# Opening credit on the per-slot store semaphores `s_xout`, with every wait on them rebased

A Trainium2 kernel in raw Bass, reviewed for correctness before it was run.

## The reference

~~~python
import numpy as np
import jax
import jax.numpy as jnp
def _softmax(x, axis=-1):
    return jax.nn.softmax(x, axis=axis)
def _gelu(x):
    return jax.nn.gelu(x, approximate=True)
def _silu(x):
    return jax.nn.silu(x)
def _sigmoid(x):
    return jax.nn.sigmoid(x)
def _layernorm(x, axis=-1, eps=1e-05):
    m = jnp.mean(x, axis=axis, keepdims=True)
    v = jnp.var(x, axis=axis, keepdims=True)
    return (x - m) / jnp.sqrt(v + eps)
def _scatter_add(tgt, idx, src, axis=0):
    return tgt.at[idx].add(src)
def _segment_sum(src, seg, n):
    return jax.ops.segment_sum(src, seg, n)
kernel_name = 'mk_gnn_resnorm_d4_gnn_r32_e68bb9'
def setup_inputs(seed: int=0):
    np.random.seed(seed)
    _w = jnp.asarray
    def _rec_inputs():
        import jax
        import jax.numpy as jnp
        _gk = jax.random.key(seed)
        x = -0.000125 + 0.9999 * jax.random.normal(jax.random.fold_in(_gk, 1), (2048, 512), jnp.float32)
        _s = jax.random.randint(jax.random.fold_in(_gk, 2), (16384,), 0, 2048, jnp.int32)
        _d = jax.random.randint(jax.random.fold_in(_gk, 3), (16384,), 0, 2048, jnp.int32)
        _loop = jnp.arange(2048, dtype=jnp.int32)
        src = jnp.concatenate([_s, _d, _loop])
        dst = jnp.concatenate([_d, _s, _loop])
        _o = jnp.argsort(dst, stable=True)
        src = src[_o]
        dst = dst[_o]
        edge_attr_64 = 0.000189758 + 1.00013 * jax.random.normal(jax.random.fold_in(_gk, 13), (34816, 64), jnp.float32)
        edge_weight = jax.random.uniform(jax.random.fold_in(_gk, 15), (34816,), jnp.float32, 0.0, 0.999999)
        return (x, src, dst, edge_attr_64, edge_weight)
    x, src, dst, edge_attr_64, edge_weight = _rec_inputs()
    def _L0_gnn_setup():
        import jax, jax.numpy as jnp
        import numpy as np
        N = 2048
        D = 512
        E = 16384
        T = 5
        BETA = 0.5
        EPS_ORTHO = 1e-05
        EPS_BN = 1e-05
        def ortho_trans(we):
            Zc = we - jnp.mean(we, axis=-1, keepdims=True)
            S = Zc @ Zc.T + EPS_ORTHO * jnp.eye(D, dtype=we.dtype)
            norm_S = jnp.sqrt(jnp.sum(S * S))
            S = S / norm_S
            B = jnp.eye(D, dtype=we.dtype)
            for _ in range(T):
                B3 = B @ B @ B
                B = 1.5 * B - 0.5 * (B3 @ S)
            return B @ Zc / jnp.sqrt(norm_S)
        key = jax.random.key(seed)
        ks = jax.random.split(key, 6)
        stdv = 1.0 / np.sqrt(D)
        return {'x': jax.random.normal(ks[0], (N, D), dtype=jnp.float32), 'edge_src': jax.random.randint(ks[1], (E,), 0, N, dtype=jnp.int32), 'edge_dst': jax.random.randint(ks[2], (E,), 0, N, dtype=jnp.int32), 'edge_val': jax.random.uniform(ks[3], (E,), dtype=jnp.float32), 'weight': jax.random.uniform(ks[4], (D, D), dtype=jnp.float32, minval=-stdv, maxval=stdv), 'self_weight': jax.random.uniform(ks[5], (D, D), dtype=jnp.float32, minval=-stdv, maxval=stdv), 'bn_gamma': jnp.ones((D,), dtype=jnp.float32), 'bn_beta': jnp.zeros((D,), dtype=jnp.float32)}
    _L0_gnn_all = _L0_gnn_setup()
    _L0_gnn_in = {k: v for k, v in _L0_gnn_all.items() if k in ('weight', 'self_weight', 'bn_gamma', 'bn_beta')}
    del _L0_gnn_all
    def _L1_gnn_setup():
        import jax, jax.numpy as jnp
        import numpy as np
        N, D, E = (50000, 512, 12500)
        EPS = 1e-05
        SLOPE = 0.01
        key = jax.random.key(seed)
        k1, k2, k3, k4 = jax.random.split(key, 4)
        x = jax.random.normal(k1, (N, D), dtype=jnp.float32)
        edge_index = jax.random.randint(k2, (2, E), 0, N, dtype=jnp.int64)
        s = 1.0 / np.sqrt(D)
        W_l = jax.random.normal(k3, (D, D), dtype=jnp.float32) * s
        b_l = jnp.zeros((D,), dtype=jnp.float32)
        W_r = jax.random.normal(k4, (D, D), dtype=jnp.float32) * s
        gamma = jnp.ones((D,), dtype=jnp.float32)
        beta = jnp.zeros((D,), dtype=jnp.float32)
        return {'x': x, 'edge_index': edge_index, 'W_l': W_l, 'b_l': b_l, 'W_r': W_r, 'gamma': gamma, 'beta': beta}
    _L1_gnn_all = _L1_gnn_setup()
    _L1_gnn_in = {k: v for k, v in _L1_gnn_all.items() if k in ('W_l', 'b_l', 'W_r', 'gamma', 'beta')}
    del _L1_gnn_all
    def _L2_gnn_setup():
        import jax, jax.numpy as jnp
        import numpy as np
        N_NODES = 50000
        N_EDGES = 25000
        NODE_IN = 512
        EDGE_IN = 64
        HID = 1024
        key = jax.random.key(seed)
        ks = jax.random.split(key, 6)
        x = jax.random.normal(ks[0], (N_NODES, NODE_IN), dtype=jnp.float32)
        edge_index = jax.random.randint(ks[1], (2, N_EDGES), 0, N_NODES, dtype=jnp.int64)
        edge_attr = jax.random.normal(ks[2], (N_EDGES, EDGE_IN), dtype=jnp.float32)
        u = jnp.zeros((1, 16), dtype=jnp.float32)
        batch = jnp.zeros((N_NODES,), dtype=jnp.int64)
        s1 = 1.0 / np.sqrt(NODE_IN + EDGE_IN)
        s2 = 1.0 / np.sqrt(HID)
        W1 = jax.random.normal(ks[3], (NODE_IN + EDGE_IN, HID), dtype=jnp.float32) * s1
        b1 = jnp.zeros((HID,), dtype=jnp.float32)
        W2 = jax.random.normal(ks[4], (HID, NODE_IN), dtype=jnp.float32) * s2
        b2 = jnp.zeros((NODE_IN,), dtype=jnp.float32)
        return {'x': x, 'edge_index': edge_index, 'edge_attr': edge_attr, 'u': u, 'batch': batch, 'W1': W1, 'b1': b1, 'W2': W2, 'b2': b2}
    _L2_gnn_all = _L2_gnn_setup()
    _L2_gnn_in = {k: v for k, v in _L2_gnn_all.items() if k in ('u', 'W1', 'b1', 'W2', 'b2')}
    del _L2_gnn_all
    def _L3_gnn_setup():
        import jax, jax.numpy as jnp
        import numpy as np
        N = 50000
        E = 5000
        D = 512
        H = 512
        NEG_SLOPE = 0.01
        def _cheb_norm(src, dst, n):
            deg = jax.ops.segment_sum(jnp.ones((src.shape[0],), jnp.float32), src, num_segments=n)
            dinv = jnp.where(deg > 0, jax.lax.rsqrt(jnp.maximum(deg, 1.0)), 0.0)
            return -dinv[src] * dinv[dst]
        def _cheb_conv(x, src, dst, norm, W0, W1, b):
            def prop(h):
                return jax.ops.segment_sum(h[src] * norm[:, None], dst, num_segments=x.shape[0])
            out = x @ W0
            tx1 = prop(x)
            out = out + tx1 @ W1
            return out + b
        def _layer_norm(x, gamma, beta, eps=1e-05):
            mu = jnp.mean(x, axis=-1, keepdims=True)
            var = jnp.mean(jnp.square(x - mu), axis=-1, keepdims=True)
            return (x - mu) * jax.lax.rsqrt(var + eps) * gamma + beta
        key = jax.random.key(seed)
        ks = jax.random.split(key, 8)
        s_in = 1.0 / np.sqrt(D)
        s_h = 1.0 / np.sqrt(H)
        x = jax.random.normal(ks[0], (N, D), jnp.float32)
        edge_index = jax.random.randint(ks[1], (2, E), 0, N, dtype=jnp.int64)
        return {'x': x, 'W1_0': jax.random.normal(ks[2], (D, H), jnp.float32) * s_in, 'W1_1': jax.random.normal(ks[3], (D, H), jnp.float32) * s_in, 'b1': jnp.zeros((H,), jnp.float32), 'gamma': jnp.ones((H,), jnp.float32), 'beta': jnp.zeros((H,), jnp.float32), 'W2_0': jax.random.normal(ks[4], (H, H), jnp.float32) * s_h, 'W2_1': jax.random.normal(ks[5], (H, H), jnp.float32) * s_h, 'b2': jnp.zeros((H,), jnp.float32), 'edge_index': edge_index}
    _L3_gnn_all = _L3_gnn_setup()
    _L3_gnn_in = {k: v for k, v in _L3_gnn_all.items() if k in ('W1_0', 'W1_1', 'b1', 'gamma', 'beta', 'W2_0', 'W2_1', 'b2')}
    del _L3_gnn_all
    return {'x': x, 'src': src, 'dst': dst, 'edge_attr_64': edge_attr_64, 'edge_weight': edge_weight, 'L0_gnn_weight': _L0_gnn_in['weight'], 'L0_gnn_self_weight': _L0_gnn_in['self_weight'], 'L0_gnn_bn_gamma': _L0_gnn_in['bn_gamma'], 'L0_gnn_bn_beta': _L0_gnn_in['bn_beta'], 'L1_gnn_W_l': _L1_gnn_in['W_l'], 'L1_gnn_b_l': _L1_gnn_in['b_l'], 'L1_gnn_W_r': _L1_gnn_in['W_r'], 'L1_gnn_gamma': _L1_gnn_in['gamma'], 'L1_gnn_beta': _L1_gnn_in['beta'], 'L2_gnn_u': _L2_gnn_in['u'], 'L2_gnn_W1': _L2_gnn_in['W1'], 'L2_gnn_b1': _L2_gnn_in['b1'], 'L2_gnn_W2': _L2_gnn_in['W2'], 'L2_gnn_b2': _L2_gnn_in['b2'], 'L3_gnn_W1_0': _L3_gnn_in['W1_0'], 'L3_gnn_W1_1': _L3_gnn_in['W1_1'], 'L3_gnn_b1': _L3_gnn_in['b1'], 'L3_gnn_gamma': _L3_gnn_in['gamma'], 'L3_gnn_beta': _L3_gnn_in['beta'], 'L3_gnn_W2_0': _L3_gnn_in['W2_0'], 'L3_gnn_W2_1': _L3_gnn_in['W2_1'], 'L3_gnn_b2': _L3_gnn_in['b2']}
def reference(x, src, dst, edge_attr_64, edge_weight, L0_gnn_weight, L0_gnn_self_weight, L0_gnn_bn_gamma, L0_gnn_bn_beta, L1_gnn_W_l, L1_gnn_b_l, L1_gnn_W_r, L1_gnn_gamma, L1_gnn_beta, L2_gnn_u, L2_gnn_W1, L2_gnn_b1, L2_gnn_W2, L2_gnn_b2, L3_gnn_W1_0, L3_gnn_W1_1, L3_gnn_b1, L3_gnn_gamma, L3_gnn_beta, L3_gnn_W2_0, L3_gnn_W2_1, L3_gnn_b2):
    import jax
    import jax.numpy as jnp
    def _L0_gnn_ref(x, edge_src, edge_dst, edge_val, weight, self_weight, bn_gamma, bn_beta):
        import jax, jax.numpy as jnp
        import numpy as np
        N = 2048
        D = 512
        E = 16384
        T = 5
        BETA = 0.5
        EPS_ORTHO = 1e-05
        EPS_BN = 1e-05
        def ortho_trans(we):
            Zc = we - jnp.mean(we, axis=-1, keepdims=True)
            S = Zc @ Zc.T + EPS_ORTHO * jnp.eye(D, dtype=we.dtype)
            norm_S = jnp.sqrt(jnp.sum(S * S))
            S = S / norm_S
            B = jnp.eye(D, dtype=we.dtype)
            for _ in range(T):
                B3 = B @ B @ B
                B = 1.5 * B - 0.5 * (B3 @ S)
            return B @ Zc / jnp.sqrt(norm_S)
        we = BETA * weight + (1.0 - BETA) * jnp.eye(D, dtype=weight.dtype)
        t = ortho_trans(we)
        support = x @ t
        msgs = edge_val[:, None] * support[edge_src]
        output = jax.ops.segment_sum(msgs, edge_dst, num_segments=N)
        output = output + x @ self_weight
        mean = jnp.mean(output, axis=0)
        var = jnp.mean((output - mean) ** 2, axis=0)
        output = (output - mean) * jax.lax.rsqrt(var + EPS_BN) * bn_gamma + bn_beta
        return jax.nn.relu(output)
    def _L1_gnn_ref(x, edge_index, W_l, b_l, W_r, gamma, beta):
        import jax, jax.numpy as jnp
        import numpy as np
        N, D, E = (50000, 512, 12500)
        EPS = 1e-05
        SLOPE = 0.01
        src, dst = (edge_index[0], edge_index[1])
        n = x.shape[0]
        summed = jax.ops.segment_sum(x[src], dst, num_segments=n)
        deg = jax.ops.segment_sum(jnp.ones((src.shape[0],), x.dtype), dst, num_segments=n)
        agg = summed / jnp.maximum(deg, 1.0)[:, None]
        out = agg @ W_l + b_l + x @ W_r
        mean = out.mean(axis=0)
        var = out.var(axis=0)
        out = (out - mean) * jax.lax.rsqrt(var + EPS) * gamma + beta
        out = jnp.where(out >= 0, out, SLOPE * out)
        out = out + x
        return out
    def _L2_gnn_ref(x, edge_index, edge_attr, u, batch, W1, b1, W2, b2):
        import jax, jax.numpy as jnp
        import numpy as np
        N_NODES = 50000
        N_EDGES = 25000
        NODE_IN = 512
        EDGE_IN = 64
        HID = 1024
        col = edge_index[1]
        summed = jax.ops.segment_sum(edge_attr, col, num_segments=x.shape[0])
        count = jax.ops.segment_sum(jnp.ones((edge_attr.shape[0],), dtype=x.dtype), col, num_segments=x.shape[0])
        agg = summed / jnp.maximum(count, 1.0)[:, None]
        h = jnp.concatenate([x, agg], axis=-1)
        h = jax.nn.relu(h @ W1 + b1)
        return x + h @ W2 + b2
    def _L3_gnn_ref(x, W1_0, W1_1, b1, gamma, beta, W2_0, W2_1, b2, edge_index):
        import jax, jax.numpy as jnp
        import numpy as np
        N = 50000
        E = 5000
        D = 512
        H = 512
        NEG_SLOPE = 0.01
        def _cheb_norm(src, dst, n):
            deg = jax.ops.segment_sum(jnp.ones((src.shape[0],), jnp.float32), src, num_segments=n)
            dinv = jnp.where(deg > 0, jax.lax.rsqrt(jnp.maximum(deg, 1.0)), 0.0)
            return -dinv[src] * dinv[dst]
        def _cheb_conv(x, src, dst, norm, W0, W1, b):
            def prop(h):
                return jax.ops.segment_sum(h[src] * norm[:, None], dst, num_segments=x.shape[0])
            out = x @ W0
            tx1 = prop(x)
            out = out + tx1 @ W1
            return out + b
        def _layer_norm(x, gamma, beta, eps=1e-05):
            mu = jnp.mean(x, axis=-1, keepdims=True)
            var = jnp.mean(jnp.square(x - mu), axis=-1, keepdims=True)
            return (x - mu) * jax.lax.rsqrt(var + eps) * gamma + beta
        src, dst = (edge_index[0], edge_index[1])
        norm = _cheb_norm(src, dst, x.shape[0])
        h = _cheb_conv(x, src, dst, norm, W1_0, W1_1, b1)
        h = _layer_norm(h, gamma, beta)
        h = jnp.where(h >= 0, h, NEG_SLOPE * h)
        out = _cheb_conv(h, src, dst, norm, W2_0, W2_1, b2)
        return out
    edge_index = jnp.stack([src, dst])
    batch0 = jnp.zeros((2048,), jnp.int32)
    x = _layernorm(x + _L0_gnn_ref(x, src, dst, edge_weight, L0_gnn_weight, L0_gnn_self_weight, L0_gnn_bn_gamma, L0_gnn_bn_beta), axis=-1)
    x = _layernorm(x + _L1_gnn_ref(x, edge_index, L1_gnn_W_l, L1_gnn_b_l, L1_gnn_W_r, L1_gnn_gamma, L1_gnn_beta), axis=-1)
    x = _layernorm(x + _L2_gnn_ref(x, edge_index, edge_attr_64, L2_gnn_u, batch0, L2_gnn_W1, L2_gnn_b1, L2_gnn_W2, L2_gnn_b2), axis=-1)
    x = _layernorm(x + _L3_gnn_ref(x, L3_gnn_W1_0, L3_gnn_W1_1, L3_gnn_b1, L3_gnn_gamma, L3_gnn_beta, L3_gnn_W2_0, L3_gnn_W2_1, L3_gnn_b2, edge_index), axis=-1)
    return x
_drawn_inputs = setup_inputs
def setup_inputs(seed=0):
    import zlib
    import numpy as np
    out = dict(_drawn_inputs(seed))
    spreads = {'L0_gnn_bn_gamma': (1.0, 0.2),
     'L0_gnn_bn_beta': (0.0, 0.1),
     'L1_gnn_b_l': (0.0, 0.1),
     'L1_gnn_gamma': (1.0, 0.2),
     'L1_gnn_beta': (0.0, 0.1),
     'L2_gnn_u': (0.0, 0.1),
     'L2_gnn_b1': (0.0, 0.1),
     'L2_gnn_b2': (0.0, 0.1),
     'L3_gnn_b1': (0.0, 0.1),
     'L3_gnn_gamma': (1.0, 0.2),
     'L3_gnn_beta': (0.0, 0.1),
     'L3_gnn_b2': (0.0, 0.1)}
    factors = {}
    for name, (base, spread) in spreads.items():
        noise = np.random.default_rng([zlib.crc32(name.encode()), seed]).standard_normal(out[name].shape)
        drawn = base * np.exp(spread * noise) if base else spread * noise
        out[name] = jnp.asarray(drawn.astype(out[name].dtype))
    for name, factor in factors.items():
        out[name] = (out[name] * factor).astype(out[name].dtype)
    return out
~~~

## The kernel before

This version passed the check below.

Parts that the change does not touch are left out, as marked.

~~~python
from contextlib import contextmanager
import concourse.bass as bass
from concourse import mybir
FP32 = mybir.dt.float32
FP16 = mybir.dt.float16
BF16 = mybir.dt.bfloat16
I32 = mybir.dt.int32
U32 = mybir.dt.uint32
ALU = mybir.AluOpType
ACT = mybir.ActivationFunctionType
AX = mybir.AxisListType
P = 128
N, D, E = 2048, 512, 34816
HID, EDGE_IN = 1024, 64
NT = N // P
FT = D // P
HT = HID // P
CW = 512
NCH = N // CW
TPC = CW // P
EDGE_TILES = E // P
LOT = 16
LOTS = EDGE_TILES // LOT
KEYS = NT * NT
ST = 2 * TPC + 1
STEPS = NCH * NT
SLOT_TILES = STEPS * ST
GROUP = 3
GROUPS = ST // GROUP
OH_RING = 4
REC = 6
AW_RING = 4
ZERO_COLS = 2048
ZERO_DMAS = SLOT_TILES * EDGE_IN // ZERO_COLS
NORM_AFTER_LOTS = 2
EPS = 1e-5
SLOPE = 0.01
# ... lines 38 to 57 left out
def gnn_kernel(nc, x, src, dst, edge_attr, edge_weight, w0, self_w, bn_g, bn_b, wl, bl, wr, g1, be1,
               w1, b1, w2, b2, c1a, c1b, c1bias, ln_g, ln_b, c2a, c2b, c2bias, out, dbg=()):
    rec_table = nc.dram_tensor("rec_table", (P * SLOT_TILES, REC), BF16, kind="Internal").ap()
    attr_table = nc.dram_tensor("attr_table", (P * SLOT_TILES, EDGE_IN), FP32, kind="Internal").ap()
    x_after = [nc.dram_tensor(f"x_after_{i}", (N, D), FP32, kind="ExternalOutput" if dbg else "Internal").ap() for i in range(3)]
    h_parts = nc.dram_tensor("h_parts", (NT, P, 2, D), FP16, kind="Internal").ap()
    KB = 1024
# ... lines 65 to 121 left out
    zeros = sb("zeros", [P, ZERO_COLS], FP32, r_xr)
    oh = sb("oh", [P, OH_RING, GROUP, 5, P], BF16, r_wa)
    recs = sb("recs", [P, SLOT_TILES, REC], BF16, r_xr)
    dst_keep = sb("dst_keep", [P, SLOT_TILES], BF16, r_wa + 17 * KB)
    aw = sb("aw", [P, AW_RING, CW], FP32, r_y)
    stage = sb("stage", [P, 2, LOT, EDGE_IN], FP32, r_e2)
    t_sb = sb("t_sb", [P, 4, D], FP32, r_wb)
    self_sb = sb("self_sb", [P, 4, D], FP32, r_wb + 8 * KB)
    wl_sb = sb("wl_sb", [P, 4, D], FP32, r_wa)
    wr_sb = sb("wr_sb", [P, 4, D], FP32, r_wb)
    at_oh = sb("at_oh", [P, 2, ST, P], FP16, r_wa + 8 * KB)
    at_parts = sb("at_parts", [P, 2, ST, 2, EDGE_IN], FP16, r_wa + 8 * KB + 4608)
    at_in = sb("at_in", [P, 2, ST, EDGE_IN], FP32, r_wb + 8 * KB)
    e2T = sb("e2T", [P, N], FP32, r_e2)
    diag = sb("diag", [P, NT, P], FP32, r_agg)
    w1_sb = sb("w1_sb", [P, 4, HID], FP32, r_wa)
    w1e_sb = sb("w1e_sb", [P, HID], FP32, r_wa + 16 * KB)
    w2_sb = sb("w2_sb", [P, HT, D], FP32, r_wb)
    h_ring = sb("h_ring", [P, 4, CW], FP32, r_agg)
    c1_sb = sb("c1_sb", [P, 2, 4, D], FP32, r_wa)
    lng_sb = sb("lng_sb", [P, D], FP32, r_wa + 16 * KB)
    lnb_sb = sb("lnb_sb", [P, D], FP32, r_wa + 18 * KB)
    c2_sb = sb("c2_sb", [P, 2, 4, D], FP32, r_wb)
    hl = sb("hl", [P, TPC, 2, D], FP16, r_e2)
    ident = small("ident", [P, P], FP32)
    iota = small("iota", [P, KEYS], BF16)
    ones16 = small("ones16", [P, P], FP16)
    ones32 = small("ones32", [P, P], FP32)
    cols = {n: small(n + "_c", [P, 4], FP32) for n in ("bn_g", "bn_b", "bl", "g1", "be1", "b2", "c1bias", "c2bias")}
    b1_sb = small("b1_c", [P, HT], FP32)
    bn_st = small("bn_st", [P, FT, NCH, 6], FP32)
    bn_mv = small("bn_mv", [P, FT, 2], FP32)
    bn_sc = small("bn_sc", [P, FT], FP32)
    bn_bi = small("bn_bi", [P, FT], FP32)
    ln_st = small("ln_st", [P, 6], FP32)
    ln_mv = small("ln_mv", [P, 2, 2], FP32)
    ln_v, ln_r, ln_u = (small(n, [P, 2], FP32) for n in ("ln_v", "ln_r", "ln_u"))
    bn_v, bn_u = (small(n, [P, FT], FP32) for n in ("bn_v", "bn_u"))
    deg = small("deg", [P, NT], FP32)
    dinv = small("dinv", [P, NT], FP32)
    dpos = small("dpos", [P, NT], FP32)
    deg_v, deg_u = (small(n, [P, NT], FP32) for n in ("deg_v", "deg_u"))
    pb = [nc.alloc_psum_tensor(f"bank{i}", [P, 512], FP32) for i in range(8)]
    RANK_BANK, T1_BANK, T2_BANK = 4, 6, 7
    S = {n: nc.alloc_semaphore(n) for n in (
        "ld_edges ld_w0 ld_x ld_self ld_par ld_recs ld_l1 ld_l2 ld_c1 ld_c2 hl_loaded init_rec init_attr "
        "inverse_ready root_ready iota_ready ident_ready tri_ready pads_ready mats_ready dve pool act "
        "key_oh_ready rank_mm ranked slots_ready rec_sent attr_sent0 attr_sent1 stage_ld0 stage_ld1 "
        "zc_ready ortho_full ortho_free squares_ready norm_ready s_scaled oh_ready oh_used adj_evac "
        "agg_step agg_full agg_copied dense_full dense_copied bn_ready z_ready y_ready t1_full t1_free normed t2_full "
        "t2_done split_done deg_full deg_done at_high at_split at_used at_oh_ready e2_done diag_ready diag_full diag_done "
        "h_full h_ready y_step at_in0 at_in1").split()}
    s_xin = [nc.alloc_semaphore(f"xin_{q}") for q in range(TPC)]
    s_xout = [nc.alloc_semaphore(f"xout_{q}") for q in range(TPC)]
    def tile_no(layer, ch, q=0):
        return layer * NT + ch * TPC + q
    def ccols(ch):
        return bass.ds(ch * CW, CW)
    ROOT_NORM, ROOT_NORM2, ROOT_BN, ROOT_DEG = 0, 1, (2, 20), 19
    ROOT_LN = (3, 21, 37, 53, 69)
    LOADS = {0: 0, 1: 1, 2: 2, 4: 3}
    attr_rows = attr_table.rearrange("(p s) r -> p (s r)", p=P)
    with nc.allow_non_contiguous_dma("parameters by column"), nc.Block() as block:
        @block.sync
        def _(sp):
            sp.dma_start(src_i[:], src.rearrange("(p c) -> p c", p=P)).then_inc(S["ld_edges"], 16)
            sp.dma_start(dst_i[:], dst.rearrange("(p c) -> p c", p=P)).then_inc(S["ld_edges"], 16)
            sp.dma_start(w_e[:], edge_weight.rearrange("(p c) -> p c", p=P)).then_inc(S["ld_edges"], 16)
            sp.dma_start(w0_sb[:], w0.rearrange("(i p) d -> p i d", p=P)).then_inc(S["ld_w0"], 16)
            sp.wait_ge(S["pads_ready"], 3)
            sp.dma_start(rec_table.rearrange("(p s) r -> p (s r)", p=P),
                         pad[:].rearrange("p s r -> p (s r)")).then_inc(S["init_rec"], 16)
            sp.dma_start(x0[:], x.rearrange("(t p) d -> p t d", p=P)).then_inc(S["ld_x"], 16)
            sp.dma_start(self_sb[:], self_w.rearrange("(i p) d -> p i d", p=P)).then_inc(S["ld_self"], 16)
            for name, vec in (("bn_g", bn_g), ("bn_b", bn_b), ("bl", bl), ("g1", g1), ("be1", be1),
                              ("b2", b2), ("c1bias", c1bias), ("c2bias", c2bias)):
                sp.dma_start(cols[name][:], vec.rearrange("(f p) -> p f", p=P)).then_inc(S["ld_par"], 16)
            sp.dma_start(b1_sb[:], b1.rearrange("(f p) -> p f", p=P)).then_inc(S["ld_par"], 16)
            for i in range(ZERO_DMAS):
                sp.dma_start(attr_rows[:, i * ZERO_COLS:(i + 1) * ZERO_COLS], zeros[:]).then_inc(S["init_attr"], 16)
            sp.wait_ge(S["init_attr"], 16 * ZERO_DMAS)
            sp.wait_ge(S["rec_sent"], 16 * EDGE_TILES)
            sp.dma_start(recs[:].rearrange("p s r -> p (s r)"),
                         rec_table.rearrange("(p s) r -> p (s r)", p=P)).then_inc(S["ld_recs"], 16)
            def load_x(layer, source, ch, so_far):
                for q in range(TPC):
                    sp.wait_ge(s_xout[q], 16 * (so_far * NCH) + 16 * ch)
                for q in range(TPC):
                    t = tile_no(layer, ch if layer < 4 else 0, q)
                    sp.wait_ge(S["t2_full"], t + 1)
                    sp.wait_ge(S["split_done"], t + 1)
                    sp.dma_start(xr[:, q, :], source[bass.ds((ch * TPC + q) * P, P), :]).then_inc(s_xin[q], 16)
            def store_x(layer, to, ch):
                for q in range(TPC):
                    sp.wait_ge(S["normed"], tile_no(layer, ch, q) + 1)
                    sp.dma_start(to[bass.ds((ch * TPC + q) * P, P), :], xr[:, q, :]).then_inc(s_xout[q], 16)
            def stored(so_far):
                for q in range(TPC):
                    sp.wait_ge(s_xout[q], 16 * so_far * NCH)
            sp.sem_inc(S["t2_full"], TPC)
            sp.sem_inc(S["split_done"], TPC)
            sp.sem_inc(S["at_split"], 2)
            sp.wait_ge(S["oh_ready"], STEPS * GROUPS)
            with sp.Fori(0, NCH) as ch:
                load_x(0, x, ch, 0)
                store_x(0, x_after[0], ch)
            stored(1)
            sp.dma_start(wl_sb[:], wl.rearrange("(i p) d -> p i d", p=P)).then_inc(S["ld_l1"], 16)
            sp.dma_start(wr_sb[:], wr.rearrange("(i p) d -> p i d", p=P)).then_inc(S["ld_l1"], 16)
            for u in range(2):
                sp.wait_ge(S[f"attr_sent{u}"], 16 * LOT * ((LOTS + 1 - u) // 2))
            with sp.Fori(0, STEPS // 2) as i:
                for u in range(2):
                    sp.wait_ge(S["at_split"], i * 2 + u + 1)
                    sp.dma_start(at_in[:, u, :, :].rearrange("p s r -> p (s r)"),
                                 attr_rows[:, bass.ds((i * 2 + u) * (ST * EDGE_IN), ST * EDGE_IN)]
                                 ).then_inc(S[f"at_in{u}"], 16)
            with sp.Fori(0, NCH) as ch:
                load_x(1, x_after[0], ch, 1)
                store_x(1, x_after[1], ch)
            stored(2)
            sp.dma_start(w1_sb[:], w1[0:D, :].rearrange("(i p) d -> p i d", p=P)).then_inc(S["ld_l2"], 16)
            for half in range(2):
                sp.dma_start(w1e_sb[half * EDGE_IN:(half + 1) * EDGE_IN, :], w1[D:D + EDGE_IN, :]).then_inc(S["ld_l2"], 16)
            sp.dma_start(w2_sb[:], w2.rearrange("(i p) d -> p i d", p=P)).then_inc(S["ld_l2"], 16)
            with sp.Fori(0, NCH) as ch:
                load_x(2, x_after[1], ch, 2)
                store_x(2, x_after[2], ch)
            stored(3)
            for i, w in enumerate((c1a, c1b)):
                sp.dma_start(c1_sb[:, i, :, :], w.rearrange("(i p) d -> p i d", p=P)).then_inc(S["ld_c1"], 16)
            for tile, vec in ((lng_sb, ln_g), (lnb_sb, ln_b)):
                sp.dma_start(tile[:], vec.rearrange("(a d) -> a d", a=1).to_broadcast([P, D])).then_inc(S["ld_c1"], 16)
            for i, w in enumerate((c2a, c2b)):
                sp.dma_start(c2_sb[:, i, :, :], w.rearrange("(i p) d -> p i d", p=P)).then_inc(S["ld_c2"], 16)
            with sp.Fori(0, NCH) as ch:
                for q in range(TPC):
                    sp.wait_ge(S["split_done"], tile_no(3, ch, q) + 1 + TPC)
                    sp.dma_start(h_parts[bass.ds(ch * TPC + q, 1), :, :, :].rearrange("a p b d -> (a p) b d"),
                                 hl[:, q, :, :]).then_inc(s_xout[q], 16)
            for q in range(TPC):
                sp.wait_ge(s_xout[q], 16 * 4 * NCH)
            sp.wait_ge(S["agg_full"], 2 * NCH)
            for i, tile in enumerate((x_hi, x_lo)):
                sp.dma_start(tile[:], h_parts[:, :, i, :].rearrange("t p d -> p t d")).then_inc(S["hl_loaded"], 16)
            with sp.Fori(0, NCH) as ch:
                load_x(4, x_after[2], ch, 4)
                store_x(4, out, ch)
            stored(5)
        @block.gpsimd
        def _(pool):
            chain = Chain(pool, S["pool"])
            nc.gpsimd.memset(zeros[:], 0.0).then_inc(S["pads_ready"], 1)
            nc.gpsimd.memset(pad[:], 0.0).then_inc(S["pads_ready"], 1)
            pool.wait_ge(S["pads_ready"], 2)
            nc.gpsimd.memset(pad[:, :, 0:2], -1.0).then_inc(S["pads_ready"], 1)
            nc.gpsimd.iota(iota[:], pattern=[[1, KEYS]], base=0, channel_multiplier=0,
                           allow_small_or_imprecise_dtypes=True).then_inc(S["iota_ready"], 1)
            chain.link(nc.gpsimd.memset(tri[:], 1.0))
            nc.gpsimd.affine_select(out=no_tri[:], in_=tri[:], compare_op=ALU.is_ge, fill=0.0, base=0,
                                    pattern=[[-1, P]], channel_multiplier=1).then_inc(S["tri_ready"], 1)
            pool.wait_ge(S["tri_ready"], 1)
            nc.gpsimd.affine_select(out=tri[:], in_=tri[:], compare_op=ALU.is_gt, fill=0.0, base=0,
                                    pattern=[[1, P]], channel_multiplier=-1).then_inc(S["tri_ready"], 1)
            chain.link(nc.gpsimd.memset(ident[:], 0.0))
            nc.gpsimd.affine_select(out=ident[:], in_=ident[:], compare_op=ALU.not_equal, fill=1.0, base=0,
                                    pattern=[[-1, P]], channel_multiplier=1).then_inc(S["ident_ready"], 1)
            nc.gpsimd.memset(ones16[:], 1.0).then_inc(S["ident_ready"], 1)
            nc.gpsimd.memset(ones32[:], 1.0).then_inc(S["ident_ready"], 1)
            pool.wait_ge(S["init_rec"], 16)
            for c in range(EDGE_TILES):
                if c % LOT == 0:
                    pool.wait_ge(S["slots_ready"], c // LOT + 1)
                pool.indirect_dma_start(out=rec_table, out_offset=bass.IndirectOffsetOnAxis(ap=slot[:, c:c + 1], axis=0),
                                        in_=rec[:, c, :], in_offset=None).then_inc(S["rec_sent"], 16)
            pool.wait_ge(S["init_attr"], 16 * ZERO_DMAS)
            attr_in = edge_attr.rearrange("(p c) r -> p c r", p=P)
            for lot in range(LOTS):
                u = lot % 2
                if lot >= 2:
                    pool.wait_ge(S[f"attr_sent{u}"], 16 * LOT * (lot // 2))
                pool.dma_start(stage[:, u, :, :], attr_in[:, lot * LOT:(lot + 1) * LOT, :]).then_inc(S[f"stage_ld{u}"], 16)
                pool.wait_ge(S[f"stage_ld{u}"], 16 * (lot // 2 + 1))
                for j in range(LOT):
                    c = lot * LOT + j
                    pool.indirect_dma_start(
                        out=attr_table, out_offset=bass.IndirectOffsetOnAxis(ap=slot[:, c:c + 1], axis=0),
                        in_=stage[:, u, j, :], in_offset=None).then_inc(S[f"attr_sent{u}"], 16)
            with pool.Fori(0, STEPS // 2) as i:
                for u in range(2):
                    pool.wait_ge(S["at_high"], i * 2 + u + 1)
                    nc.gpsimd.tensor_tensor(at_parts[:, u, :, 1, :], at_in[:, u, :, :], at_parts[:, u, :, 0, :],
                                            ALU.subtract).then_inc(S["at_split"], 1)
        @block.scalar
        def _(act):
            act.wait_ge(S["ident_ready"], 3)
            for m, v in ((eps_i, EPS), (mhalf_i, -0.5), (threehalf_i, 1.5)):
                nc.scalar.activation(m[:], ident[:], ACT.Copy, scale=v).then_inc(S["mats_ready"], 1)
            done = [0]
            def evac(to, scale=1.0, shape=None):
                n = done[0]
                bank = pb[n % 4][:] if shape is None else pb[n % 4][:].rearrange("p (a b) -> p a b", a=shape)
                act.wait_ge(S["ortho_full"], n + 1)
                done[0] += 1
                nc.scalar.activation(to, bank, ACT.Copy, scale=scale).then_inc(S["ortho_free"], 1)
            def evac_x0(t):
                evac(featT[:, :, t * P:(t + 1) * P], shape=FT)
            for i in range(4):
                evac(zcT[:, :, i * P:(i + 1) * P], shape=4)
            for i in range(4):
                evac(s_n[:, i, :])
                act.wait_ge(S["ortho_free"], done[0])
                nc.scalar.activation(sq_junk[:], s_n[:, i, :], ACT.Square, accum_out=sq_sum[:, i:i + 1]
                                     ).then_inc(S["squares_ready"], 1)
                act.wait_ge(S["squares_ready"], i + 1)
            done[0] += 1
            def root(no, to, inverse):
                act.wait_ge(S["inverse_ready"], no + 1)
                nc.scalar.activation(to, inverse, ACT.Sqrt).then_inc(S["root_ready"], 1)
            root(ROOT_NORM, s_rn[:], s_u[:])
            root(ROOT_NORM2, s_rrn[:], s_rn[:])
            act.wait_ge(S["norm_ready"], 1)
            for i in range(4):
                nc.scalar.activation(s_n[:, i, :], s_n[:, i, :], ACT.Copy, scale=s_rn[:]).then_inc(S["s_scaled"], 1)
            for i in range(4):
                evac(b_ping[:, i, :])
            b = [b_ping, b_pong]
            for it in range(4):
# ... lines 350 to 360 left out
            for i in range(4):
                evac(t_sb[:, i, :], scale=s_rrn[:])
            act.sem_inc(S["adj_evac"], 2)
            act.sem_inc(S["agg_step"], AW_RING)
            act.sem_inc(S["dense_copied"], 4)
            act.sem_inc(S["y_step"], 4)
            act.sem_inc(S["h_ready"], 2)
            with act.Fori(0, NCH) as ch:
                for t in range(NT):
# ... lines 370 to 385 left out
            def transposed_back(layer, ch):
                for q in range(TPC + 1):
# ... lines 388 to 393 left out
                    nc.scalar.activation(featT[:, :, bass.ds((ch * TPC + q) * P, P)],
                                         pb[T2_BANK][:].rearrange("p (a b) -> p a b", a=FT),
                                         ACT.Copy).then_inc(S["t2_done"], 1)
            act.sem_inc(S["t1_full"], TPC)
            act.sem_inc(S["t2_done"], 1)
            root(ROOT_BN[0], bn_sc[:], bn_u[:])
            act.wait_ge(S["bn_ready"], 1)
# ... lines 401 to 403 left out
            root(ROOT_DEG, dinv[:], deg_u[:])
            act.sem_inc(S["at_used"], 2)
            with act.Fori(0, NCH) as ch:
                for t in range(NT):
# ... lines 408 to 431 left out
            for layer, bias in ((3, "c1bias"), (4, "c2bias")):
                with act.Fori(0, NCH) as ch:
# ... lines 434 to 438 left out
                    act.wait_ge(S["dense_copied"], (layer - 1) * NCH * FT + ch * FT + FT + 4)
                    act.sem_inc(S["y_ready"], 1)
                    transposed_back(layer, ch)
        @block.vector
        def _(dve):
            chain = Chain(dve, S["dve"])
            V = nc.vector
            def invert(no, v, u):
                chain.link(V.reciprocal(u, v))
                dve.sem_inc(S["inverse_ready"], 1)
            def inverse_root(no, v, u, r):
                dve.wait_ge(S["root_ready"], no + 1)
# ... lines 451 to 478 left out
            chain.mark(V.tensor_tensor(top[:], sbl_i[:], dbl_i[:], ALU.is_equal))
            chain.link(V.tensor_scalar(third[:], dbl_i[:], -2.0, float(2 * TPC - 1 - P * SLOT_TILES), ALU.mult, ALU.add))
            chain.link(V.tensor_scalar(top[:], top[:], float(P), float(2 * P - 1), ALU.mult, ALU.add))
            for k in range(3):
                chain.link(V.tensor_copy(rec[:, :, 2 + k], w_e[:]))
                if k < 2:
                    chain.link(V.tensor_tensor(w_e[:], w_e[:], rec[:, :, 2 + k], ALU.subtract))
            chain.mark(V.memset(rec[:, :, 5], 0.0))
            chain.link(V.memset(key_oh[:], 0.0))
            dve.wait_ge(S["iota_ready"], 1)
            dve.sem_inc(S["ranked"], 2)
            top2 = top[:].rearrange("p (c two) -> p c two", two=2)
            rank2 = rank[:].rearrange("p (c two) -> p c two", two=2)
            def rank_lots(first, count):
                with chain.loop(count, 7) as i:
                    c0 = i * LOT + first * LOT
                    def extract(j):
                        dve.wait_ge(S["rank_mm"], c0 + j + 1)
                        V.tensor_tensor_reduce(out=ranked_junk[:, j % 2, :], in0=pb[RANK_BANK + j % 2][:, 0:KEYS],
                                               in1=key_oh[:, j % OH_RING, :], scale=1.0, scalar=0.0,
                                               op0=ALU.mult, op1=ALU.add, accum_out=rank[:, j:j + 1]
                                               ).then_inc(S["ranked"], 1)
                    for j in range(LOT):
                        V.tensor_scalar(key_oh[:, j % OH_RING, :], iota[:], key[:, bass.ds(c0 + j, 1)], None,
                                        ALU.is_equal).then_inc(S["key_oh_ready"], 1)
                        if j >= 1:
                            extract(j - 1)
                    extract(LOT - 1)
                    dve.wait_ge(S["ranked"], c0 + LOT + 2)
                    lot = bass.ds(c0, LOT)
                    chain.link(V.tensor_tensor(rank2[:, :, 1], top2[:, bass.ds(i * (LOT // 2) + first * (LOT // 2), LOT // 2), 1],
                                               rank2[:, :, 1], ALU.subtract))
                    chain.mark(V.tensor_scalar(past1[:], rank[:], float(P), float(1 - P * SLOT_TILES), ALU.is_ge, ALU.mult))
                    chain.mark(V.scalar_tensor_tensor(past2[:], rank[:], float(2 * P), third[:, lot], ALU.is_ge, ALU.mult))
                    chain.link(V.scalar_tensor_tensor(row[:], rank[:], float(SLOT_TILES), base[:, lot], ALU.mult, ALU.add))
                    chain.link(V.tensor_tensor(row[:], row[:], past1[:], ALU.add))
                    chain.link(V.tensor_tensor(row[:], row[:], past2[:], ALU.add))
                    chain.link(V.tensor_scalar(slot[:, lot], row[:], 0.0, float(P * SLOT_TILES - 1), ALU.max, ALU.min))
                    dve.sem_inc(S["slots_ready"], 1)
            rank_lots(0, NORM_AFTER_LOTS)
            dve.wait_ge(S["ortho_full"], 9)
            chain.link(V.tensor_reduce(s_tot[:], pb[0][:, 0:4], AX.X, ALU.add))
            dve.sem_inc(S["ortho_free"], 1)
            invert(ROOT_NORM, s_tot[:], s_u[:])
            inverse_root(ROOT_NORM, s_tot[:], s_u[:], s_rn[:])
            chain.link(V.tensor_tensor(s_tot[:], s_tot[:], s_rn[:], ALU.mult))
            dve.sem_inc(S["inverse_ready"], 1)
            inverse_root(ROOT_NORM2, s_tot[:], s_u[:], s_rrn[:])
            dve.sem_inc(S["norm_ready"], 1)
            rank_lots(NORM_AFTER_LOTS, LOTS - NORM_AFTER_LOTS)
            dve.wait_ge(S["ld_recs"], 16)
            chain.link(V.tensor_copy(dst_keep[:], recs[:, :, 1]))
            dve.sem_inc(S["oh_used"], OH_RING)
            with dve.Fori(0, NCH) as ch:
                for g in range(NT * GROUPS):
                    dve.wait_ge(S["oh_used"], ch * (NT * GROUPS) + g + 1)
                    for i in range(GROUP):
                        s = bass.ds(ch * (NT * ST) + g * GROUP + i, 1)
                        V.tensor_scalar(oh[:, g % OH_RING, i, 0, :], iota[:, 0:P], recs[:, s, 0], None, ALU.is_equal)
                        V.tensor_scalar(oh[:, g % OH_RING, i, 1, :], iota[:, 0:P], recs[:, s, 1], None, ALU.is_equal)
                        for k in range(3):
                            last = V.tensor_scalar(oh[:, g % OH_RING, i, 2 + k, :], iota[:, 0:P], recs[:, s, 1],
                                                   recs[:, s, 2 + k], ALU.is_equal, ALU.mult)
                    last.then_inc(S["oh_ready"], 1)
            def batch_norm(no, gamma, beta, copied):
                dve.wait_ge(S["dense_copied"], copied)
                for f in range(FT):
                    for ch in range(NCH):
                        chain.mark(V.bn_stats(bn_st[:, f, ch, :], featT[:, f, ch * CW:(ch + 1) * CW]))
                chain.settle()
                for f in range(FT):
                    chain.link(V.bn_aggr(bn_mv[:, f, :], bn_st[:, f, :, :]))
                chain.link(V.tensor_scalar(bn_v[:], bn_mv[:, :, 1], EPS, None, ALU.add))
                invert(no, bn_v[:], bn_u[:])
                inverse_root(no, bn_v[:], bn_u[:], bn_sc[:])
                chain.link(V.tensor_tensor(bn_sc[:], bn_sc[:], cols[gamma][:], ALU.mult))
                chain.link(V.scalar_tensor_tensor(bn_bi[:], bn_mv[:, :, 0], -1.0, bn_sc[:], ALU.mult, ALU.mult))
                chain.link(V.tensor_tensor(bn_bi[:], bn_bi[:], cols[beta][:], ALU.add))
                dve.sem_inc(S["bn_ready"], 1)
            def post(layer, ch):
                def residual(q):
                    t = tile_no(layer, ch, q)
                    x_q, z, u = xr[:, q, :], pb[T1_BANK][:], q % 2
                    dve.wait_ge(S["t1_full"], t + 1 + TPC)
                    if layer == 3:
                        dve.wait_ge(S["t2_full"], t + 1)
                        dve.wait_ge(s_xout[q], 16 * 3 * NCH)
                        chain.link(V.tensor_copy(x_q, z))
                    else:
                        dve.wait_ge(s_xin[q], 16 * (LOADS[layer] * NCH + 1) + ch * 16)
                        if layer in (1, 2):
                            chain.link(V.scalar_tensor_tensor(x_q, x_q, 2.0, z, ALU.mult, ALU.add))
                        else:
                            chain.link(V.tensor_tensor(x_q, x_q, z, ALU.add))
                    chain.link(V.bn_stats(ln_st[:], x_q))
                    dve.sem_inc(S["t1_free"], 1)
                    chain.link(V.bn_aggr(ln_mv[:, u, :], ln_st[:]))
                    chain.link(V.tensor_scalar(ln_v[:, u:u + 1], ln_mv[:, u, 1:2], EPS, None, ALU.add))
                    invert(None, ln_v[:, u:u + 1], ln_u[:, u:u + 1])
                def normed(q):
                    nt = bass.ds(ch * TPC + q, 1)
                    x_q, u = xr[:, q, :], q % 2
                    inverse_root(ch * TPC + ROOT_LN[layer] + q, ln_v[:, u:u + 1], ln_u[:, u:u + 1], ln_r[:, u:u + 1])
                    chain.link(V.tensor_scalar(x_q, x_q, ln_mv[:, u, 0:1], ln_r[:, u:u + 1], ALU.subtract, ALU.mult))
                    if layer == 3:
                        chain.link(V.tensor_tensor(x_q, x_q, lng_sb[:], ALU.mult))
                        chain.link(V.tensor_tensor(x_q, x_q, lnb_sb[:], ALU.add))
                        chain.link(V.scalar_tensor_tensor(x_q, x_q, SLOPE, x_q, ALU.mult, ALU.max))
                    dve.sem_inc(S["normed"], 1)
                    if layer in (0, 2):
                        hi, lo = (part[:, nt, :].rearrange("p a d -> p (a d)") for part in (x_hi, x_lo))
                    elif layer == 3:
                        hi, lo = hl[:, q, 0, :], hl[:, q, 1, :]
                        dve.wait_ge(s_xout[q], 16 * 3 * NCH + ch * 16)
                    if layer == 0:
                        chain.link(V.tensor_copy(hi, x_q))
                        chain.link(V.tensor_tensor(lo, x_q, hi, ALU.subtract))
                    elif layer in (2, 3):
                        chain.link(V.tensor_scalar(hi, x_q, dinv[:, nt], None, ALU.mult))
                        chain.link(V.scalar_tensor_tensor(lo, x_q, dinv[:, nt], hi, ALU.mult, ALU.subtract))
                    dve.sem_inc(S["split_done"], 1)
                if layer == 1:
                    dve.wait_ge(S["z_ready"], ch + 1)
                    for f in range(FT):
                        last = V.scalar_tensor_tensor(ybuf[:, f, :], ybuf[:, f, :], SLOPE, ybuf[:, f, :], ALU.mult, ALU.max)
                    last.then_inc(S["y_ready"], 1)
                for q in range(TPC):
                    residual(q)
                    if q >= 1:
                        normed(q - 1)
                normed(TPC - 1)
            dve.sem_inc(S["t1_free"], 1)
            dve.wait_ge(S["ld_par"], 16 * 9)
            batch_norm(ROOT_BN[0], "bn_g", "bn_b", 4 + NCH * FT)
            with chain.loop(NCH, 12 * TPC) as ch:
                post(0, ch)
            for ch in range(NCH):
                dve.wait_ge(S["deg_full"], ch + 1)
                chain.link(V.tensor_scalar(colscale[:, ch * CW:(ch + 1) * CW], pb[ch][:], 1.0, None, ALU.max))
                dve.sem_inc(S["deg_done"], 1)
                chain.link(V.reciprocal(colscale[:, ch * CW:(ch + 1) * CW], colscale[:, ch * CW:(ch + 1) * CW]))
            for t in range(NT):
                chain.link(V.tensor_reduce(deg[:, t:t + 1], adj[:, t, :], AX.X, ALU.add))
            chain.mark(V.tensor_scalar(dpos[:], deg[:], 0.0, None, ALU.is_gt))
            chain.link(V.tensor_scalar(deg_v[:], deg[:], 1.0, None, ALU.max))
            invert(ROOT_DEG, deg_v[:], deg_u[:])
            inverse_root(ROOT_DEG, deg_v[:], deg_u[:], dinv[:])
            chain.link(V.tensor_tensor(dinv[:], dinv[:], dpos[:], ALU.mult))
            def aggregated(agg_no, dense_no, ch):
                dve.wait_ge(S["agg_full"], ch + agg_no + 1)
                dve.wait_ge(S["dense_full"], ch * FT + dense_no)
                for f in range(FT):
                    V.tensor_tensor(aggT[:, f, :], pb[f][:], colscale[:, ccols(ch)], ALU.mult).then_inc(S["agg_copied"], 1)
            with dve.Fori(0, NCH) as ch:
                aggregated(0, NCH * FT, ch)
                for t in range(NT):
                    dve.wait_ge(S["at_used"], ch * NT + t + 1)
                    for i in range(ST):
                        last = V.tensor_scalar(at_oh[:, t % 2, i, :], iota[:, 0:P],
                                               dst_keep[:, bass.ds(ch * (NT * ST) + t * ST + i, 1)], None, ALU.is_equal)
                    last.then_inc(S["at_oh_ready"], 1)
                dve.wait_ge(S["at_used"], ch * NT + NT + 2)
                V.tensor_tensor(e2T[:, ccols(ch)], pb[4][:], colscale[:, ccols(ch)], ALU.mult).then_inc(S["e2_done"], 1)
            dve.wait_ge(S["dense_full"], 2 * NCH * FT)
            dve.wait_ge(S["e2_done"], NCH)
            for t in range(NT):
                V.tensor_scalar(diag[:, t, :], ident[:], dinv[:, t:t + 1], -1.0, ALU.mult, ALU.mult
                                ).then_inc(S["diag_ready"], 1)
            batch_norm(ROOT_BN[1], "g1", "be1", 4 + 2 * NCH * FT)
            dve.wait_ge(S["diag_full"], 1)
            for ch in range(NCH):
                V.tensor_copy(colscale[:, ch * CW:(ch + 1) * CW], pb[ch][:]).then_inc(S["diag_done"], 1)
            with chain.loop(NCH, 10 * TPC) as ch:
                post(1, ch)
            with chain.loop(NCH, 12 * TPC) as ch:
                post(2, ch)
            dve.wait_ge(S["diag_done"], NCH)
            dve.wait_ge(S["ld_c1"], 16 * 4)
            with chain.loop(NCH, 15 * TPC) as ch:
                aggregated(NCH, 2 * NCH * FT, ch)
                post(3, ch)
            with chain.loop(NCH, 10 * TPC) as ch:
                aggregated(2 * NCH, 3 * NCH * FT, ch)
                post(4, ch)
        @block.tensor
        def _(pe):
            mm, tp = nc.tensor.matmul, nc.tensor.transpose
            pieces, ranks = [0], [0]
            PIECES = 4 + 4 + 1 + 4 + 4 * (12 + 4) + 4
            def ranks_up_to(limit):
                while ranks[0] < min(limit, EDGE_TILES):
                    c = ranks[0]
                    ranks[0] += 1
                    bank = pb[RANK_BANK + c % 2][:, 0:KEYS]
                    pe.wait_ge(S["key_oh_ready"], c + 1)
                    pe.wait_ge(S["ranked"], c + 1)
                    mm(bank, no_tri[:], key_oh[:, (c + 2) % OH_RING, :], start=(c < 2), stop=True, skip_group_check=True)
                    mm(bank, tri[:], key_oh[:, c % OH_RING, :], start=False, stop=True,
                       skip_group_check=True).then_inc(S["rank_mm"], 1)
            def piece(products, needs=0):
# ... lines 679 to 887 left out
_INS = ['x', 'src', 'dst', 'edge_attr_64', 'edge_weight', 'L0_gnn_weight', 'L0_gnn_self_weight', 'L0_gnn_bn_gamma',
# ... lines 889 to 891 left out
def kernel(**inputs):
# ... lines 893 to 898 left out
    for name in _INS:
        a = _np.ascontiguousarray(inputs[name])
        arrays[f"in_{name}"] = a
        args.append(nc.dram_tensor(f"in_{name}", a.shape, _mybir.dt.from_np(a.dtype), kind="ExternalInput").ap())
    out = nc.dram_tensor("out_0", (N, D), FP32, kind="ExternalOutput").ap()
# ... lines 904 to 907 left out
~~~

## The change

Each of the four slots of the activation ring `xr` has a semaphore `s_xout[q]` that counts the finished stores out of that slot. The sync engine now gives each one an opening credit of 16, as the kernel already does for several other rings, so that the first trip of the first layer waits for a real count instead of zero. Every threshold on these semaphores, on the sync and vector engines, rises by the same 16. The order of loads, stores and compute is meant to stay as it was.

~~~diff
--- before.py
+++ after.py
@@ -204,9 +204,9 @@
             sp.dma_start(recs[:].rearrange("p s r -> p (s r)"),
                          rec_table.rearrange("(p s) r -> p (s r)", p=P)).then_inc(S["ld_recs"], 16)
             def load_x(layer, source, ch, so_far):
                 for q in range(TPC):
-                    sp.wait_ge(s_xout[q], 16 * (so_far * NCH) + 16 * ch)
+                    sp.wait_ge(s_xout[q], 16 * (so_far * NCH + 1) + 16 * ch)
                 for q in range(TPC):
                     t = tile_no(layer, ch if layer < 4 else 0, q)
                     sp.wait_ge(S["t2_full"], t + 1)
                     sp.wait_ge(S["split_done"], t + 1)
@@ -216,12 +216,14 @@
                     sp.wait_ge(S["normed"], tile_no(layer, ch, q) + 1)
                     sp.dma_start(to[bass.ds((ch * TPC + q) * P, P), :], xr[:, q, :]).then_inc(s_xout[q], 16)
             def stored(so_far):
                 for q in range(TPC):
-                    sp.wait_ge(s_xout[q], 16 * so_far * NCH)
+                    sp.wait_ge(s_xout[q], 16 * (so_far * NCH + 1))
             sp.sem_inc(S["t2_full"], TPC)
             sp.sem_inc(S["split_done"], TPC)
             sp.sem_inc(S["at_split"], 2)
+            for q in range(TPC):
+                sp.sem_inc(s_xout[q], 16)
             sp.wait_ge(S["oh_ready"], STEPS * GROUPS)
             with sp.Fori(0, NCH) as ch:
                 load_x(0, x, ch, 0)
                 store_x(0, x_after[0], ch)
@@ -259,9 +261,9 @@
                     sp.wait_ge(S["split_done"], tile_no(3, ch, q) + 1 + TPC)
                     sp.dma_start(h_parts[bass.ds(ch * TPC + q, 1), :, :, :].rearrange("a p b d -> (a p) b d"),
                                  hl[:, q, :, :]).then_inc(s_xout[q], 16)
             for q in range(TPC):
-                sp.wait_ge(s_xout[q], 16 * 4 * NCH)
+                sp.wait_ge(s_xout[q], 16 * (4 * NCH + 1))
             sp.wait_ge(S["agg_full"], 2 * NCH)
             for i, tile in enumerate((x_hi, x_lo)):
                 sp.dma_start(tile[:], h_parts[:, :, i, :].rearrange("t p d -> p t d")).then_inc(S["hl_loaded"], 16)
             with sp.Fori(0, NCH) as ch:
@@ -561,9 +563,9 @@
                     x_q, z, u = xr[:, q, :], pb[T1_BANK][:], q % 2
                     dve.wait_ge(S["t1_full"], t + 1 + TPC)
                     if layer == 3:
                         dve.wait_ge(S["t2_full"], t + 1)
-                        dve.wait_ge(s_xout[q], 16 * 3 * NCH)
+                        dve.wait_ge(s_xout[q], 16 * (3 * NCH + 1))
                         chain.link(V.tensor_copy(x_q, z))
                     else:
                         dve.wait_ge(s_xin[q], 16 * (LOADS[layer] * NCH + 1) + ch * 16)
                         if layer in (1, 2):
@@ -588,9 +590,9 @@
                     if layer in (0, 2):
                         hi, lo = (part[:, nt, :].rearrange("p a d -> p (a d)") for part in (x_hi, x_lo))
                     elif layer == 3:
                         hi, lo = hl[:, q, 0, :], hl[:, q, 1, :]
-                        dve.wait_ge(s_xout[q], 16 * 3 * NCH + ch * 16)
+                        dve.wait_ge(s_xout[q], 16 * (3 * NCH + 1) + ch * 16)
                     if layer == 0:
                         chain.link(V.tensor_copy(hi, x_q))
                         chain.link(V.tensor_tensor(lo, x_q, hi, ALU.subtract))
                     elif layer in (2, 3):
~~~

## The check

The check is the build for the chip, then a run in the instruction-level simulator with its race detector on. The run must end, and the outputs must be finite and agree with the reference within bounds. The ways it can end:

A. it passes
B. a data race: two accesses to the same memory (SBUF, PSUM or DRAM) that nothing orders, a PSUM bank conflict among them
C. a semaphore race: a wait that different increments can meet, or an increment or clear that is not ordered with a wait and can change what the wait sees
D. deadlock or hang: instructions wait on each other for ever, whether the build finds the cycle, the simulator stops, or the run times out
E. NaN or inf turns up in an output or on the way
F. wrong values: finite, but they differ from the reference by more than the check allows
G. a read of memory that was never written or still holds another tile's data, or an access out of bounds
H. the build refuses the kernel: no space, an operand or instruction that the hardware rules do not allow, or a check of the builder such as low-precision accumulation
I. the chip stops the program with an error

## The review, before the run

The change touches only the `s_xout[q]` counters, so the main risk is a threshold that no longer matches its count.

**Increments per `s_xout[q]`.** The credit is 16. Stores in layers 0, 1 and 2 add 4 × 16 each, the `h_parts` stores add 4 × 16, and layer 4 adds 4 × 16. The cumulative values are:
- 16 at the start
- 80 after layer 0
- 144 after layer 1
- 208 after layer 2
- 272 after `h_parts`
- 336 at the end

**Waits on the sync engine.**
- `load_x` waits for `16 * (so_far * NCH + 1) + 16 * ch`.
  - `so_far` 0 gives 16, 32, 48, 64. At trip `ch` the credit plus `ch` stores makes exactly that.
  - `so_far` 1, 2 and 4 start at 80, 144 and 272, which match the totals above.
- `stored(1)`, `stored(2)`, `stored(3)` and `stored(5)` wait for 80, 144, 208 and 336. Each is reachable and each needs every store so far.
- The wait before the `hl_loaded` loads is `16 * (4 * NCH + 1)` = 272, so all four `h_parts` stores of the slot have landed before `h_parts` is read back.

**Waits on the vector engine.**
- `residual` in layer 3 waits for `16 * (3 * NCH + 1)` = 208. The layer 2 stores are therefore out of `xr` before `tensor_copy(x_q, z)` overwrites it.
- `normed` in layer 3 waits for 208 + 16·`ch`, so the previous `h_parts` store has finished reading `hl[:, q]` before it is rewritten. At `ch` = 3 that is 256. Three `h_parts` stores supply it, and the fourth is issued only after this trip's `split_done`, so there is no circular wait.

**A missed site.** A wait left at its old value would now pass one store early and become a data race. Every visible use of `s_xout` is rebased. Parts of the scalar, vector and tensor blocks are not shown. In the visible code the stores matter to whoever rewrites `xr` or `hl` or reads the stored DRAM. Those are the sync engine's DMAs, which are shown, and the vector engine, of which all but one part is shown.

**Place of the credit.** `sp.sem_inc(s_xout[q], 16)` stands outside every loop, so it runs once per slot. It precedes the first `load_x` on the same engine, so the first wait cannot hang. The vector engine reaches its first wait on `s_xout` only in layer 3, long after loads issued behind the credit.

**Can different increments meet one wait?** The first store into `s_xout[q]` is issued by the sync engine after the credit, in program order. Later stores of one slot never overlap: the next `load_x`, or `stored`, waits for the previous one. In layer 3 the `normed` wait holds back the next `h_parts` store. At any threshold the contributing increments are therefore fixed: the credit plus one known prefix of stores. The hazard of two DMAs in flight on one semaphore, described in the Trainium skill's "DMA: Bandwidth & Descriptors", does not arise.

**Least trusted place.** This is the first visible semaphore raised both by a sequencer instruction and by DMA completions. The same skill page advises that a DMA semaphore be dedicated and be zero at its first DMA use. Here it holds 16 at first use. Multiples of 16 are kept, each wait needs the whole increment of the DMA it covers, and no partial completion can reach a threshold early. Credits on semaphores with several sources already pass in this kernel: `t2_full` and `split_done` receive `sp.sem_inc` as well as increments from a compute engine. A refusal would need a tool rule against mixing the two kinds, and none is visible.

**Safe by inspection.** Buffers, PSUM banks, shapes, dtypes, access patterns and arithmetic are untouched, so numerics and initialisation stay as in the passing version. The maximum count of 336 is far below the 4352 that `rec_sent` already reaches. `s_xin` and `LOADS` are untouched and do not depend on the credit.

Chances: A 91%, B 2%, C 3%, D 1%, E 0.5%, F 0.5%, G 0.5%, H 1%, I 0.5%.

Forecast: A.

## The result

The version passed the check.

## Which parts matter

Each of these was run through the same check:

- the change without its part at lines 208 to 208 (from `sp.wait_ge(s_xout[q], 16 * (so_far * NCH) + 16 * ch)`) of the kernel before: passed the check
- the change without its part at lines 220 to 220 (from `sp.wait_ge(s_xout[q], 16 * so_far * NCH)`) of the kernel before: failed with a semaphore race ("SemaphoreRace: The program ends on core 0 but no engine of the core is ordered after these semaphore increments. Wait for each on core 0 before the program ends (a plain Pool drain also waits for Pool's own DMAs): /   semaphore $174 xout_0: SP (I-584) (incremented it to 336) /   semaphore $175 xout_1: SP (I-588) (incremented it to 336)")
- the change without its part at lines 263 to 263 (from `sp.wait_ge(s_xout[q], 16 * 4 * NCH)`) of the kernel before: failed with a data race ("RaceCondition: Single-core race (core 0) / READ(h_parts) without proper synchronization with prior op WRITE(h_parts) that updates xout_0 to 272, but this READ only waited on xout_0 >= 256. Both are SDMA packets (numbered per (queue, engine) ring, over the whole run, in the order their producers registered them): prior is packets on HWDGE queue of SP (qSPDynamicHW) engines 0,1,2,3,4,5,6,7,8,9,10,11,12,13,14,15 (#219 on engine 0); current is packets on HWDGE queue of SP (qSPDynamicHW) engines 0,1,2,3,4,5,6,7,8,9,10,11,12,13,14,15 (#223 on engine 0): same r")

## Why

The change adds one constant to a counter and the same constant to every visible threshold on it. With `NCH` = 4, each `s_xout[q]` starts at 16 through `sp.sem_inc(s_xout[q], 16)`. It then stands at 80, 144 and 208 after the stores of layers 0, 1 and 2, at 272 after the `h_parts` stores, and at 336 at the end. Each changed wait asks for the same set of finished stores as before. The runs with a part left out show, for three of those waits, whether the check depends on the new value.

**Read-back of `h_parts`.** The wait `16 * (4 * NCH + 1)` is 272, which needs all four `h_parts` stores of the slot. Left at 256, it lets the fourth be missing. The tool reported exactly that: the write "updates xout_0 to 272, but this READ only waited on xout_0 >= 256". Both DMAs were on SP's HWDGE queue and on the same 16 engines, and the order of that queue did not count as an order from write to read.

**End of the program.** `stored(5)` waits for 336. Left at 320, it does not cover the last store of each slot into `out`, and nothing later waits for it. The run failed with a semaphore race that names `xout_0` and `xout_1`, each "incremented it to 336". The same slip also shortens `stored(1)` to `stored(3)`. For the DRAM read-backs, the first trip of `load_x(1)`, of `load_x(2)` and of `load_x(4)` still waits for 80, 144 and 272 before it reads.

**Reloading `xr`.** Without its new term, the wait in `load_x` is one store short, yet that run passed. At trip 1 of layer 0 it asks for 16, which the credit alone supplies, so the load may be issued while the trip 0 store of that slot is outstanding. Other lines cover the compute engines. The sync engine has already waited on `normed` to issue that store. In layers 0 to 2, `split_done` and `t2_full`, each with a credit of `TPC`, also require the previous trip's tile of the slot.

What remains is a store that reads `xr` followed by a load that writes it, both on SP's queue. The Trainium skill's page "DMA: Bandwidth & Descriptors" says that when a later descriptor on one engine's queue completes, an earlier one is guaranteed to have finished reading, but not to have finished writing. A detector that follows this rule would pass the `xr` reload and reject the `h_parts` read-back, as happened. That the detector follows this rule is an inference; the runs show only the two results.

**Vector-engine waits (not run).** In layer 3, the `residual` wait of 208 has a second cover. The `ld_c1` DMAs are issued after `stored(3)`, and the vector engine waits `dve.wait_ge(S["ld_c1"], 16 * 4)` before the layer 3 loop. The `normed` wait of 208 + 16·`ch` has no such cover in the code shown. One store short, trip 1 could rewrite `hl[:, q, 0, :]` while the trip 0 store still reads it.

**The credit (not run).** Without it, the first `load_x` would wait for 16 on a counter at 0, and the first store comes later on the same engine. The sync engine would stop there for ever.

The evidence does not settle how the two vector sites behave alone, nor whether any left-out line uses `s_xout`.

## On a chip

The skill page "DMA: Bandwidth & Descriptors" says that a DMA semaphore must be 0 at its first DMA use, and the code now brings `s_xout` to 16 first. The page gives no reason for that rule, and nothing shown tells whether a chip run is affected.

## The review in hindsight

The forecast was right. The deciding step was the table of cumulative values, 16, 80, 144, 208, 272 and 336, set against every visible wait. The two failing runs carry the same numbers: a write that reaches 272 against a wait for 256, and stores that end at 336 with nothing waiting for them.

One sentence was too broad: "A wait left at its old value would now pass one store early and become a data race." It assumed that each wait was the only order between its two accesses. The run with `load_x` left at the old value passed, and the run with `stored` left at the old value failed with a semaphore race at the end of the program. Part of this could be read from the code: `load_x` also waits on `t2_full` and `split_done`, which cover the compute engines but not the store, and the store and the load are issued by one engine, the store first. In the same way, `dve.wait_ge(S["ld_c1"], 16 * 4)` already stands behind `stored(3)`, so the layer 3 wait in `residual` is not alone. The review checked the reach of `stored(5)` but did not say that it is the only visible wait that covers the last stores before the program ends.

Naming the nonzero start of a DMA semaphore as the least trusted place was fair, and the check accepted it.

## What to carry to other kernels

When a semaphore gets an opening credit, write down its running total after each phase and compare every wait on every engine with that total, the read-back of stored DRAM and the last wait of the program included. A wait one DMA short may show as a data race, as a semaphore race at the end of the program, or not at all, depending on what else orders the two accesses. Do not let a shared DMA queue stand in for a wait when a later DMA reads what an earlier one wrote: that run failed here.
